# A change to a kernel

A Trainium2 kernel in raw Bass. Each change is traced through the code before it is run; then its result is given, and at the end why.

## The inputs

From the reference program:

~~~python
kernel_name = 'mk_dlrm_tower_d1_rec_r8_5bc315'
~~~

The reference program's inputs, by name, type and shape:

~~~text
r_dense_features: float32 [512, 128]
ids: int32 [512, 26]
tbl_0: float32 [12500, 128]
tbl_1: float32 [1000, 128]
tbl_2: float32 [1250, 128]
tbl_3: float32 [12500, 128]
tbl_4: float32 [125000, 128]
tbl_5: float32 [1250, 128]
tbl_6: float32 [12500, 128]
tbl_7: float32 [12500, 128]
tbl_8: float32 [1250, 128]
tbl_9: float32 [1000, 128]
tbl_10: float32 [1000, 128]
tbl_11: float32 [1000, 128]
tbl_12: float32 [1250, 128]
tbl_13: float32 [1250, 128]
tbl_14: float32 [1250, 128]
tbl_15: float32 [1000, 128]
tbl_16: float32 [1250, 128]
tbl_17: float32 [12500, 128]
tbl_18: float32 [1250, 128]
tbl_19: float32 [1250, 128]
tbl_20: float32 [1250, 128]
tbl_21: float32 [1000, 128]
tbl_22: float32 [1000, 128]
tbl_23: float32 [1250, 128]
tbl_24: float32 [1250, 128]
tbl_25: float32 [1000, 128]
W_top1: float32 [607, 512]
b_top1: float32 [512]
W_top2: float32 [512, 256]
b_top2: float32 [256]
W_top3: float32 [256, 1]
~~~

## The kernel

This version passes the check below. Parts that the changes do not touch are left out, as marked.

~~~python
import concourse.bass as bass
from concourse import mybir
from contextlib import ExitStack
F32 = mybir.dt.float32
F32R = mybir.dt.float32r
I32 = mybir.dt.int32
ACT = mybir.ActivationFunctionType
ALU = mybir.AluOpType
P = 128
B = 512
TILES = B // P
ROWS = [12500, 1000, 1250, 12500, 125000, 1250, 12500, 12500, 1250, 1000, 1000, 1000, 1250,
        1250, 1250, 1000, 1250, 12500, 1250, 1250, 1250, 1000, 1000, 1250, 1250, 1000]
NTAB = len(ROWS)
NF = NTAB + 1
SLOTS = 32
ONE_HOT = [1, 9, 10, 11, 2, 15, 5, 21, 22, 25]
GATHERED = [f for f in range(NTAB) if f not in ONE_HOT]
KP = P
CHUNKS = [-(-ROWS[f] // P) for f in ONE_HOT]
MAXC = max(CHUNKS)
CHUNK0 = [sum(CHUNKS[:i]) for i in range(len(ONE_HOT) + 1)]
NOH, NG = len(ONE_HOT), len(GATHERED)
SLOT_FEATURE = [0] + [f + 1 for f in GATHERED] + [f + 1 for f in ONE_HOT]
GROUPS_AHEAD = 5
UNIT = 32
NCK = B // UNIT
FIRST = 16
PER_GATHER = P // UNIT
GROUP = NG // PER_GATHER
assert FIRST == NG and FIRST // GROUP * UNIT == P
assert GROUP * PER_GATHER == NG and NG * UNIT == B
NG_COL = NF
QUADS = P // 32
Q = P // QUADS
CHUNK_Q = 8
NCH = Q // CHUNK_Q
CUT = 14
BAND, WRAP = 14, 13
NPAIRS = (NF - CUT) * BAND + (CUT - 1) * WRAP
ONE_AT = NPAIRS
KT, KR = 3, -(-(NPAIRS + 1) // 3)
NBAND = KT * KR
WRAP_AT = (NF - CUT) * BAND
assert NPAIRS == NF * (NF - 1) // 2 and KR <= WRAP_AT
def band_pair(n):
    if n < WRAP_AT:
        r, e = divmod(n, BAND)
        return CUT + r, CUT + r - BAND + e
    if n < NPAIRS:
        r, e = divmod(n - WRAP_AT, WRAP)
        return divmod((NF + 1) * r + BAND + 1 + e, NF)
    return None
HALVES, HB = 2, B // 2
# ... lines 55 to 57 left out
OH_RING, IDS_RING, RAW_RING = 8, 4, 3
WARM_UP = 9
def pair_rows_of_w1():
    rows, seen = [], set()
# ... lines 62 to 72 left out
BIAS_ROW = ONE_AT // KR * P + ONE_AT % KR
ACT_CHUNK = [(i, c) for i in range(NOH) for c in ((3, 6) if i % 2 else (4,) if CHUNKS[i] > 8 else (5,))]
DVE_CHUNK = [(i, c) for i in range(NOH) for c in range(CHUNKS[i]) if (i, c) not in ACT_CHUNK]
def chunks_made(chunks, i):
    return len([k for k in chunks if k[0] <= i])
PIECES = [[(0, 4), (4, CHUNKS[0])]] + [[(0, c)] for c in CHUNKS[1:]]
LO_PIECES = [PIECES[0]] + [[(0, 4), (4, 7), (7, 10)] if c > 8 else [(0, 3), (3, 6), (6, 8)] for c in CHUNKS[1:]]
assert all(p[-1][1] == c for p, c in zip(LO_PIECES, CHUNKS))
def pieces_split(pieces, i, c=None):
    return sum(len(p) for p in pieces[:i]) + len([p for p in pieces[i] if c is None or p[0] <= c])
AFTER_TABLE = {2: 0, 3: 1, 4: 2, 5: 3, 7: 4, 9: 5}
W_PIECES = {i: [] for i in range(NOH)}
W_PIECES.update({9: list(range(7))})
W_LOADS = sum(len(k) for k in W_PIECES.values()) + 2
LOOK_ORDER = [("dense",)] + [("group", c) for c in AFTER_TABLE.values()]
LOOK_ORDER += [("group", 6), ("group", 7), ("group", 8), ("turn", 0), ("group", 9), ("group", 10), ("turn", 1)]
LOOK_ORDER += [("group", 11), ("group", 12), ("layer2", 0), ("group", 13), ("turn", 2)]
LOOK_ORDER += [("group", 14), ("group", 15), ("h1", 2), ("group", 16)]
LOOK = {what: n for n, what in enumerate(LOOK_ORDER)}
assert [k[1] for k in LOOK_ORDER if k[0] == "group"] == list(range(NCK + 1))
def look_on_act(what):
    return what[0] == "group"
LOOK_ACT = [w for w in LOOK_ORDER if look_on_act(w)]
LOOK_DVE = [w for w in LOOK_ORDER if not look_on_act(w)]
LATE_ORDER = [("table", i) for i in range(NOH)]
LATE_ORDER += [("layer1", 0, 0), ("layer1", 0, 1), ("rows", 2), ("rows", 3), ("rows", 4)]
LATE = {what: n for n, what in enumerate(LATE_ORDER)}
def late_on_act(what):
    return what[0] == "table" or what in (("rows", 2), ("rows", 4))
LATE_ACT = [w for w in LATE_ORDER if late_on_act(w)]
LATE_DVE = [w for w in LATE_ORDER if not late_on_act(w)]
ROWS_OUT = P
LO_ROW = 32
def build(nc, dense, ids_rows_first, ids_rows, ids_bcast, gathered, padded, w1, w2, b2, w3, out):
    with ExitStack() as ctx:
        def sb(name, shape, dt=F32):
            return ctx.enter_context(nc.sbuf_tensor(name, shape, dt))
        def sem(name):
            return ctx.enter_context(nc.semaphore(name))
        idx_first = sb("idx_first", [P, FIRST], I32)
        idx_parts = sb("idx_parts", [P, 2, NCK * GROUP - FIRST], I32)
        idx = sb("idx", [P, NCK * GROUP], I32)
        ids = sb("ids", [P, IDS_RING, B], I32)
        row0 = {c: sb(f"row_of_partition_{c}", [P, c]) for c in sorted(set(CHUNKS))}
        x_rows = sb("x_rows", [P, TILES, P])
        e_rows = sb("e_rows", [P, GROUPS_AHEAD, GROUP, P])
        table = sb("table", [P, RAW_RING, MAXC, P])
        table_hi = sb("table_hi", [P, 2, MAXC, P], F32R)
        table_lo = sb("table_lo", [P, 2, MAXC, P], F32R)
        onehot = sb("onehot", [P, OH_RING, B], F32R)
        distance = sb("distance", [P, 2, B])
        eT = sb("eT", [P, B, SLOTS])
        x_hi = sb("x_hi", [P, B], F32R)
        x_lo = sb("x_lo", [P, B], F32R)
        dots = sb("dots", [P, 2, NG_COL, Q])
        flip_flat = sb("flip", [P, NG_COL * Q + BAND])
        flip = flip_flat[:, 0:NG_COL * Q].rearrange("p (g q) -> p g q", q=Q)
# ... lines 130 to 140 left out
        w3_sb = sb("w3_sb", [P, H2])
        b2_sb = sb("b2_sb", [LO_ROW + 1, H2])
        b2_rows = sb("b2_rows", [P, H2], F32R)
        bias_rows = sb("bias_rows", [P, P], F32R)
        h1_hi = onehot[:, 0:2, :].rearrange("p a (k b) -> p (a k) b", b=HB)
        h1_lo = onehot[:, 2:4, :].rearrange("p a (k b) -> p (a k) b", b=HB)
        h1_rows = x_rows[:, :, :].rearrange("p t d -> p (t d)")
        y = sb("y", [P, TILES])
        ident = sb("ident", [P, P])
        one_col = sb("one_col", [P, P])
        look = ctx.enter_context(nc.psum_tensor("look", [P, 2, B], F32))
        gram = ctx.enter_context(nc.psum_tensor("gram", [P, 2, CHUNK_Q, P], F32))
        late = ctx.enter_context(nc.psum_tensor("late", [P, 2, B], F32))
# ... lines 154 to 158 left out
        x_in = sem("x_in")
# ... lines 160 to 163 left out
        ident_ready = sem("ident_ready")
# ... lines 165 to 175 left out
        onehot_act = sem("onehot_act")
        onehot_dve = sem("onehot_dve")
        onehot_used = sem("onehot_used")
        look_full = sem("look_full")
        look_act = sem("look_act")
        look_dve = sem("look_dve")
        x_hi_ready = sem("x_hi_ready")
        w_sum = sem("w_sum")
        bias_zero = sem("bias_zero")
        w_hi = sem("w_hi")
        w_lo = sem("w_lo")
        gram_full = sem("gram_full")
        dots_act = sem("dots_act")
        dots_dve = sem("dots_dve")
        late_full = sem("late_full")
        late_act = sem("late_act")
        late_dve = sem("late_dve")
        last_full = sem("last_full")
        band_act = sem("band_act")
        pairs_turned = sem("pairs_turned")
# ... lines 196 to 203 left out
        def wait_look_done(eng, what):
            if look_on_act(what):
                eng.wait_ge(look_act, LOOK_ACT.index(what) + 1)
            else:
                eng.wait_ge(look_dve, LOOK_DVE.index(what) + 1)
        def wait_look_full(eng, what):
            eng.wait_ge(look_full, LOOK[what] + 1)
        def wait_late_done(eng, what):
            if late_on_act(what):
                eng.wait_ge(late_act, LATE_ACT.index(what) + 1)
            else:
                eng.wait_ge(late_dve, LATE_DVE.index(what) + 1)
        def wait_late_full(eng, what):
            eng.wait_ge(late_full, LATE[what] + 1)
        def wait_onehot_free(eng, free):
            if free < 0:
                return
            k = max(a for a in range(NOH) if CHUNK0[a] <= free)
            if free == CHUNK0[k + 1] - 1:
                wait_late_full(eng, ("table", k))
            else:
                eng.wait_ge(onehot_used, free + 1 - k)
        @block.sync
        def _(sp):
            def load_table(i):
                c = CHUNKS[i]
                if i >= RAW_RING:
                    sp.wait_ge(lo_ready, pieces_split(LO_PIECES, i - RAW_RING))
                sp.dma_start(table[0:KP, i % RAW_RING, 0:c, :],
                             padded[i].rearrange("(p c) d -> p c d", c=c)).then_inc(table_in[i % RAW_RING], 16)
            def load_ids(i):
                if i >= IDS_RING:
                    sp.wait_ge(onehot_dve, chunks_made(DVE_CHUNK, i - IDS_RING))
                    sp.wait_ge(onehot_act, chunks_made(ACT_CHUNK, i - IDS_RING))
                sp.dma_start(ids[:, i % IDS_RING, :], ids_bcast[ONE_HOT[i]:ONE_HOT[i] + 1, :].to_broadcast([P, B])
                             ).then_inc(ids_in[i % IDS_RING], 16)
            def load_w(k):
                if k <= K1:
                    sp.dma_start(w1_raw[:, k, :], w1[:, k, :]).then_inc(w_in, 16)
                else:
                    sp.dma_start(w2_raw[:, 2 * (k - K1 - 1):2 * (k - K1), :],
                                 w2[:, 2 * (k - K1 - 1):2 * (k - K1), :]).then_inc(w_in, 16)
            sp.dma_start(table[0:KP, 0, 0:PIECES[0][0][1], :], padded[0].rearrange(
                "(p c) d -> p c d", c=CHUNKS[0])[:, 0:PIECES[0][0][1], :]).then_inc(table0_in[0], 16)
            load_ids(0)
            load_ids(1)
            load_table(1)
            load_ids(2)
            sp.dma_start(idx_parts[:, :, :], ids_rows).then_inc(idx_in, 16)
            for i in range(2, NOH):
                load_table(i)
                if i == 2:
                    sp.dma_start(x_rows[:, :, :], dense.rearrange("(t p) d -> p t d", p=P)).then_inc(x_in, 16)
                if i + 1 < NOH:
                    load_ids(i + 1)
                for k in W_PIECES[i]:
                    load_w(k)
            sp.dma_start(b2_sb[:, :], b2.to_broadcast([LO_ROW + 1, H2])).then_inc(w_in, 16)
            sp.dma_start(w3_sb[:, :], w3.to_broadcast([P, H2])).then_inc(w_in, 16)
            sp.wait_ge(y_ready, TILES - 1)
            sp.dma_start(out, y[:, :]).then_inc(y_out, 16)
            sp.wait_ge(y_out, 16)
        @block.gpsimd
        def _(pool):
            for c in sorted(row0):
                pool.iota(row0[c][:, :], pattern=[[1, c]], base=0, channel_multiplier=c,
                          allow_small_or_imprecise_dtypes=True).then_inc(row0_ready, 1)
            pool.memset(one_col[:, :], 1.0).then_inc(ident_ready, 1)
            pool.wait_ge(ident_ready, 1)
            pool.affine_select(out=ident[:, :], in_=one_col[:, :], compare_op=ALU.is_equal, fill=0.0,
                               base=0, pattern=[[-1, P]], channel_multiplier=1).then_inc(ident_ready, 1)
            pool.wait_ge(idx_first_in, 16)
            for n in range(FIRST):
# ... lines 277 to 281 left out
            for c in range(FIRST // GROUP, NCK):
                if c >= GROUPS_AHEAD:
                    wait_look_full(pool, ("group", c - GROUPS_AHEAD))
                if c * GROUP == FIRST:
                    pool.wait_ge(idx_ready, 1)
# ... lines 287 to 293 left out
        def h1_bank(n):
            if n == 2:
                return look[:, LOOK["h1", n] % 2, :]
            q = CHUNK_Q // 2 if n == 3 else 0
            return gram[:, 4 - n, q:q + N1, :].rearrange("b q n -> b (q n)")
        def straight_pairs():
            return flip_flat[:, CUT * Q:CUT * Q + (NF - CUT) * (Q + 1)].rearrange("p (g e) -> p g e", e=Q + 1)[:, :, 0:BAND]
        def wrapped_pairs():
            return flat[:, BAND + 1:].rearrange("p (g e) -> p g e", e=NF + 1)[:, :, 0:WRAP]
        def rows_for_wrap():
            return flat[:, 0:CUT * NF].rearrange("p (g f) -> p g f", f=NF), flip[:, 0:CUT, 0:NF]
        def band_part(t, start, count, width):
            return band[:, t % 2, start:start + count * width].rearrange("p (g e) -> p g e", e=width)
        def last_turned_bank(k):
            return gram[0:KR, 0 if k == 1 else 1, CHUNK_Q // 2 if k == 2 else 0, :]
        def late_layer2(t):
            if t == 1:
                return gram[:, 0, CHUNK_Q // 2:CHUNK_Q // 2 + H2 // P, :].rearrange("b q n -> b (q n)")
            return look[:, LOOK[("group", NCK) if t == 2 else ("h1", 2)] % 2, 0:H2]
        @block.tensor
        def _(pe):
            def look_bank(what):
                n = LOOK[what]
                if n >= 2:
                    wait_look_done(pe, LOOK_ORDER[n - 2])
                return look[:, n % 2, :]
            def late_bank(what):
                n = LATE[what]
                if n >= 2:
                    wait_late_done(pe, LATE_ORDER[n - 2])
                return late[:, n % 2, :]
            def turn_dense():
                pe.wait_ge(ident_ready, 2)
                pe.wait_ge(x_in, 16)
                bank = look_bank(("dense",))
                for t in range(TILES):
                    last = pe.transpose(bank[:, t * P:(t + 1) * P], x_rows[:, t, :], ident[:, :])
                last.then_inc(look_full, 1)
            def one_hot_product(i):
                bank = late_bank(("table", i))
                for c in range(CHUNKS[i]):
                    if c in [a for a, _ in PIECES[i]]:
                        pe.wait_ge(hi_ready, pieces_split(PIECES, i, c))
                    if c in [a for a, _ in LO_PIECES[i]]:
                        pe.wait_ge(lo_ready, pieces_split(LO_PIECES, i, c))
                    if (i, c) in ACT_CHUNK:
                        pe.wait_ge(onehot_act, ACT_CHUNK.index((i, c)) + 1)
                    else:
                        pe.wait_ge(onehot_dve, DVE_CHUNK.index((i, c)) + 1)
                    hot = onehot[0:KP, (CHUNK0[i] + c) % OH_RING, :]
                    pe.matmul(bank, table_hi[0:KP, i % 2, c, :], hot, start=c == 0, stop=False)
                    last = pe.matmul(bank, table_lo[0:KP, i % 2, c, :], hot, start=False, stop=c == CHUNKS[i] - 1)
                    if c < CHUNKS[i] - 1:
                        last.then_inc(onehot_used, 1)
                last.then_inc(late_full, 1)
            def turn_group(c):
                bank = look_bank(("group", c))
                for k in range(GROUP):
                    n = c * GROUP + k
                    pe.wait_ge(gather_in[n % len(gather_in)], 16 * (n // len(gather_in) + 1))
                    last = pe.transpose(bank[:, k * P:(k + 1) * P], e_rows[:, c % GROUPS_AHEAD, k, :], ident[:, :])
                last.then_inc(look_full, 1)
            def turn_last(half):
                bank = look_bank(("group", NCK - 1 + half))
                for k in range(2):
                    n = (NCK - 1) * GROUP + 2 * half + k
                    pe.wait_ge(gather_in[n % len(gather_in)], 16 * (n // len(gather_in) + 1))
                    last = pe.transpose(bank[:, k * P:(k + 1) * P],
                                        e_rows[:, (NCK - 1) % GROUPS_AHEAD, 2 * half + k, :], ident[:, :])
                last.then_inc(look_full, 1)
            def gram_chunk(n, quads=range(CHUNK_Q)):
                if n == 0:
                    wait_late_done(pe, ("table", NOH - 1))
                    wait_look_done(pe, ("dense",))
                    pe.wait_ge(pads_ready, 1)
                wait_look_done(pe, ("group", max(n, FIRST // GROUP - 1) if quads[0] == 0 else n + 1))
                if n >= 2:
                    pe.wait_ge(dots_act, n - 1)
                    pe.wait_ge(dots_dve, n - 1)
                for q in quads:
                    b = n * UNIT + q * QUADS
                    last = pe.matmul(gram[0:ROWS_OUT, n % 2, q, 0:QUADS * NG_COL],
                                     eT_flat[:, b * SLOTS:b * SLOTS + ROWS_OUT],
                                     eT[:, b:b + QUADS, 0:NG_COL], start=True, stop=True)
                last.then_inc(gram_full, 1)
            def turn_pairs(t):
                bank = look_bank(("turn", t))
                pe.wait_ge(band_ready, 2 * (t + 1))
                for k in range(KT):
                    last = pe.transpose(bank[0:KR, k * P:(k + 1) * P], band[:, t % 2, k * KR:(k + 1) * KR], ident[:, :])
                last.then_inc(look_full, 1)
            def turn_last_pairs(k):
                pe.wait_ge(dots_act, NCK)
                pe.wait_ge(dots_dve, NCK)
                pe.wait_ge(band_ready, 2 * (TILES - 1) + 1)
                if k:
                    pe.wait_ge(band_act, 1)
                pe.transpose(last_turned_bank(k), band[:, (TILES - 1) % 2, k * KR:(k + 1) * KR],
                             ident[:, :]).then_inc(pairs_turned, 1)
            def layer1_out(bank, n):
                return bank[:, (n % 2) * HB:(n % 2 + 1) * HB]
            def layer1_dense(h):
                if h == 0:
                    pe.wait_ge(w_hi, K1)
                    pe.wait_ge(w_lo, K1)
                cols = slice(h * HB, (h + 1) * HB)
                for i in range(2):
                    bank = late_bank(("layer1", h, i))
                    for n in (2 * i, 2 * i + 1):
                        o, rows = layer1_out(bank, n), slice(n * P, (n + 1) * P)
                        pe.matmul(o, w1_hi[:, KT, rows], x_hi[:, cols], start=n % 2 == 0, stop=False,
                                  skip_group_check=True)
                        pe.matmul(o, w1_lo[:, KT, rows], x_hi[:, cols], start=False, stop=False,
                                  skip_group_check=True)
                        pe.matmul(o, w1_hi[:, KT, rows], x_lo[:, cols], start=False, stop=False,
                                  skip_group_check=True)
# ... lines 410 to 426 left out
            def layer2_bank(t):
                if t == 0:
                    return look[:, LOOK["layer2", t] % 2, 0:H2]
                return late_layer2(t)
            def layer2_bias(t):
                if t == 0:
                    look_bank(("layer2", t))
                elif t == 1:
                    pe.wait_ge(dots_act, NCK - 1)
                    pe.wait_ge(dots_dve, NCK - 1)
                else:
                    wait_look_done(pe, ("group", NCK) if t == 2 else ("h1", 2))
                pe.matmul(layer2_bank(t), bias_rows[:, :], b2_rows[:, :], start=True, stop=False)
            def layer2_step(t, k, stop):
                rows = slice(t % 2 * P, (t % 2 + 1) * P)
                pe.matmul(layer2_bank(t), h1_hi[:, k, rows], w2_hi[:, k, :], start=False, stop=False)
                pe.matmul(layer2_bank(t), h1_lo[:, k, rows], w2_hi[:, k, :], start=False, stop=False)
                return pe.matmul(layer2_bank(t), h1_hi[:, k, rows], w2_lo[:, k, :], start=False, stop=stop)
            def layer2_first_half(t):
                if t == 0:
                    pe.wait_ge(w_hi, K1 + N1 + 1)
                    pe.wait_ge(w_lo, K1 + N1 + 1)
                    wait_late_done(pe, ("layer1", 0, 1))
                layer2_bias(t)
                for k in range(N1):
                    last = layer2_step(t, k, k == N1 - 1)
                last.then_inc(look_full if t == 0 else last_full, 1)
            def rows_products(t, bank, weights, units, start=False, stop=False):
                cols, pair_cols = slice(t * P, (t + 1) * P), slice(t % 2 * P, (t % 2 + 1) * P)
# ... lines 456 to 465 left out
            DENSE = [(0, w1_hi, KT), (0, w1_lo, KT), (1, w1_hi, KT)]
# ... lines 467 to 476 left out
            def rows_3(n):
                return late[:, LATE["rows", n] % 2, 0:H1 // 2], slice(H1 // 2, H1) if n == 3 else slice(0, H1 // 2)
            def layer1_rows_3_dense():
                for n in (3, 4):
                    late_bank(("rows", n))
                    bank, units = rows_3(n)
                    rows_products(3, bank, DENSE, units, start=True)
            def layer1_rows_3(k, n):
                bank, units = rows_3(n)
                if k < KT:
                    pe.wait_ge(pT_hi_ready, 3 + k + 1)
                    rows_products(3, bank, [(0, w1_hi, k), (0, w1_lo, k)], units)
                else:
                    pe.wait_ge(pT_lo_ready, KT)
                    rows_products(3, bank, [(1, w1_hi, j) for j in range(KT - 1)], units)
                    rows_products(3, bank, [(1, w1_hi, KT - 1)], units, stop=True).then_inc(late_full, 1)
            def turn_h1(n, ks):
                if n == 2:
                    look_bank(("h1", n))
                bank = h1_bank(n)
                wait_late_done(pe, ("rows", n))
                for k in ks:
                    last = pe.transpose(bank[:, k * P:(k + 1) * P], h1_rows[:, k * P:(k + 1) * P], ident[:, :])
                last.then_inc(look_full if n == 2 else h1_last_full, 1)
            def layer2_rows_2_high(ks):
                rows = slice(0, P)
                if ks[0] == 0:
                    layer2_bias(2)
                    pe.wait_ge(h1_hi_ready, 3)
                for k in ks:
                    pe.matmul(layer2_bank(2), h1_hi[:, k, rows], w2_hi[:, k, :], start=False, stop=False)
                    pe.matmul(layer2_bank(2), h1_hi[:, k, rows], w2_lo[:, k, :], start=False, stop=False)
            def layer2_rows_2_low(ks):
                wait_look_done(pe, ("h1", 2))
                for k in ks:
                    last = pe.matmul(layer2_bank(2), h1_lo[:, k, 0:P], w2_hi[:, k, :], start=False, stop=k == N1 - 1)
                if ks[-1] == N1 - 1:
                    last.then_inc(third_full, 1)
            def layer2_rows_3():
                t = TILES - 1
                rows = slice(t % 2 * P, (t % 2 + 1) * P)
                for n, ks in ((3, (2, 3)), (4, (0, 1))):
# ... lines 519 to 523 left out
                    for k in ks:
                        last = pe.matmul(layer2_bank(t), h1_lo[:, k, rows], w2_hi[:, k, :], start=False,
                                         stop=n == 4 and k == ks[-1])
                last.then_inc(last_full, 1)
            pe.wait_ge(ident_ready, 2)
            for _ in range(WARM_UP):
                pe.matmul(gram[:, 0, 0, :], ident[:, :], ident[:, :], start=True, stop=True)
            for i in range(NOH):
                one_hot_product(i)
                if i in AFTER_TABLE:
                    turn_group(AFTER_TABLE[i])
                if i == 1:
                    turn_dense()
            turn_group(6)
            gram_chunk(0)
            gram_chunk(1)
            gram_chunk(2)
            turn_group(7)
            gram_chunk(3)
            gram_chunk(4)
            turn_group(8)
            gram_chunk(5)
            turn_pairs(0)
            gram_chunk(6)
# ... lines 548 to 562 left out
            turn_pairs(2)
            gram_chunk(13)
            turn_group(14)
            layer1_rows_2()
            turn_last(0)
            gram_chunk(14)
            turn_h1(2, range(N1))
            turn_last(1)
            gram_chunk(15, range(CHUNK_Q // 2))
            gram_chunk(15, range(CHUNK_Q // 2, CHUNK_Q))
            layer1_rows_3_dense()
            layer2_first_half(1)
            layer2_rows_2_high((0, 1))
            turn_last_pairs(0)
            layer2_rows_2_high((2,))
            turn_last_pairs(1)
# ... lines 579 to 593 left out
            layer2_rows_3()
        def dots_copy(copy, t, c, j, a=0, b=CHUNK_Q):
            n = t * NCH + c
            rows = slice(32 * j, min(32 * j + 32, ROWS_OUT))
            q0 = c * CHUNK_Q
            return copy(dots[rows, t % 2, :, q0 + a:q0 + b],
                        gram[rows, n % 2, a:b, j * NG_COL:(j + 1) * NG_COL].rearrange("f q g -> f g q"))
        def turned(t):
            cols = slice(t % 2 * P, (t % 2 + 1) * P)
            src = look[0:KR, LOOK["turn", t] % 2, 0:KT * P].rearrange("p (k j q) -> p k j q", k=KT, j=QUADS)
            return [src] + [x[0:KR, :, cols].rearrange("p k (q j) -> p k j q", j=QUADS) for x in (pT_hi, pT_lo)]
        def last_turned(k):
            return last_turned_bank(k).rearrange("p (j q) -> p j q", j=QUADS)
        def w_piece(k):
            if k < K1:
                return w1_raw[:, k, :], w1_hi[:, k, :], w1_lo[:, k, :]
            return w2_raw[:, k - K1, :], w2_hi[:, k - K1, :], w2_lo[:, k - K1, :]
        @block.scalar
        def _(act):
            def copy(dst, src):
                return act.activation(dst, src, ACT.Copy)
            def split_hi(i):
                if i >= 2:
                    wait_late_full(act, ("table", i - 2))
                for k, (a, c) in enumerate(PIECES[i]):
                    if i == 0:
                        act.wait_ge(table0_in[k], 16)
                    else:
                        act.wait_ge(table_in[i % RAW_RING], 16 * len([j for j in range(1, i + 1) if j % RAW_RING == i % RAW_RING]))
                    copy(table_hi[0:KP, i % 2, a:c, :], table[0:KP, i % RAW_RING, a:c, :]).then_inc(hi_ready, 1)
            def one_hot(i, c):
                n = ACT_CHUNK.index((i, c))
                free = CHUNK0[i] + c - OH_RING
                act.activation(distance[0:KP, n % 2, :], ids[0:KP, i % IDS_RING, :], ACT.Abs,
                               bias=row0[CHUNKS[i]][0:KP, c:c + 1], scale=-1.0).then_inc(distance_ready, 1)
                wait_onehot_free(act, free)
                act.wait_ge(distance_ready, n + 1)
                act.activation(onehot[0:KP, (free + OH_RING) % OH_RING, :], distance[0:KP, n % 2, :], ACT.Relu,
                               bias=1.0, scale=-1.0).then_inc(onehot_act, 1)
            def table_copy(i):
                wait_late_full(act, ("table", i))
                copy(eT[:, :, 1 + NG + i], late[:, LATE["table", i] % 2, :]).then_inc(late_act, 1)
            act.dma_start(idx_first[:, :], ids_rows_first).then_inc(idx_first_in, 16)
            act.dma_start(table[0:KP, 0, PIECES[0][1][0]:, :][:, 0:PIECES[0][1][1] - PIECES[0][1][0], :],
# ... lines 638 to 642 left out
            split_hi(0)
            def group(c):
                wait_look_full(act, ("group", c))
                if c < FIRST // GROUP:
                    copy(eT[:, 0:P, 1 + c * GROUP:1 + (c + 1) * GROUP],
                         look[:, LOOK["group", c] % 2, :].rearrange("d (f b) -> d b f", f=GROUP)).then_inc(look_act, 1)
                    return
                copy(eT[:, c * UNIT:(c + 1) * UNIT, 1:1 + NG],
                     look[:, LOOK["group", c] % 2, :].rearrange("d (f b) -> d b f", f=NG)).then_inc(look_act, 1)
            def early_group(i):
                if i in AFTER_TABLE:
                    group(AFTER_TABLE[i])
            def one_hots(i):
                act.wait_ge(ids_in[i % IDS_RING], 16 * (i // IDS_RING + 1))
                for a, c in ACT_CHUNK:
                    if a == i:
                        one_hot(i, c)
            act.wait_ge(act_warm, 1)
            one_hots(0)
            for i in range(NOH):
                if i + 1 < NOH:
                    split_hi(i + 1)
                if i == 2:
                    wait_look_full(act, ("dense",))
                    bank = look[:, LOOK["dense",] % 2, :]
                    copy(eT[:, :, 0], bank)
                    copy(x_hi[:, :], bank).then_inc(x_hi_ready, 1)
                if i >= 1:
                    table_copy(i - 1)
                early_group(i - 1)
                if i + 1 < NOH:
                    one_hots(i + 1)
            table_copy(NOH - 1)
            early_group(NOH - 1)
            group(6)
            act.wait_ge(w_in, 16 * W_LOADS)
            act.wait_ge(w_sum, 1)
            def dots_chunk(n):
                t, c = divmod(n, NCH)
                if t >= 2 and c == 0:
                    act.wait_ge(flip_ready, t - 1)
                act.wait_ge(gram_full, n + 1)
                dots_copy(copy, t, c, 0)
                dots_copy(copy, t, c, 1).then_inc(dots_act, 1)
            def last_dots():
                for half in range(2):
                    a, b = half * CHUNK_Q // 2, (half + 1) * CHUNK_Q // 2
                    act.wait_ge(gram_full, NCK + half)
                    dots_copy(copy, TILES - 1, NCH - 1, 0, a, b)
                    last = dots_copy(copy, TILES - 1, NCH - 1, 1, a, b)
                last.then_inc(dots_act, 1)
            def wrapped_band():
                act.wait_ge(flat_act, 1)
                copy(band_part(TILES - 1, WRAP_AT, CUT - 1, WRAP), wrapped_pairs()).then_inc(band_act, 1)
            def flat_half():
                act.wait_ge(band_ready, 2 * (TILES - 1))
                act.wait_ge(flip_ready, TILES)
                flat_rows, flip_rows = rows_for_wrap()
                copy(flat_rows, flip_rows).then_inc(flat_act, 1)
            def w_split(k):
                raw, hi, _ = w_piece(k)
                copy(hi, raw).then_inc(w_hi, 1)
            def last_group(half):
                c = NCK - 1 + half
                wait_look_full(act, ("group", c))
                b = (NCK - 1) * UNIT + half * (UNIT // 2)
                copy(eT[:, b:b + UNIT // 2, 1:1 + NG],
                     look[:, LOOK["group", c] % 2, 0:2 * P].rearrange("d (f b) -> d b f", f=NG)).then_inc(look_act, 1)
            def turn_hi(t):
                if t == 2:
                    wait_late_full(act, ("layer1", 0, 1))
                wait_look_full(act, ("turn", t))
                src, hi, _ = turned(t)
                copy(hi, src).then_inc(pT_hi_ready, 1)
            def last_cols(pT, k):
                return pT[0:KR, k, (TILES - 1) % 2 * P:].rearrange("p (q j) -> p j q", j=QUADS)
            def turn_last_hi():
                for k in range(KT):
                    act.wait_ge(pairs_turned, k + 1)
                    copy(last_cols(pT_hi, k), last_turned(k)).then_inc(pT_hi_ready, 1)
            def h1_split():
                for i in range(2):
                    wait_late_full(act, ("layer1", 0, i))
                    act.activation(h1_hi[:, 2 * i:2 * i + 2, :], late[:, LATE["layer1", 0, i] % 2, :].rearrange(
                        "n (k b) -> n k b", k=2), ACT.Relu).then_inc(h1_hi_ready, 1)
            def relu_rows(n, units):
                if n > 2:
                    wait_look_full(act, ("h1", 2))
                wait_late_full(act, ("rows", n))
                act.activation(h1_rows[:, units], late[:, LATE["rows", n] % 2, 0:units.stop - units.start],
                               ACT.Relu).then_inc(late_act, 1)
# ... lines 734 to 746 left out
            w_split(0)
            dots_chunk(1)
            w_split(1)
            dots_chunk(2)
            group(7)
            w_split(2)
            dots_chunk(3)
            w_split(3)
            dots_chunk(4)
            group(8)
            dots_chunk(5)
            turn_hi(0)
            dots_chunk(6)
            group(9)
            dots_chunk(7)
            w_split(4)
# ... lines 763 to 794 left out
        def _(dve):
            copy = dve.tensor_copy
            def split_lo(i, piece):
                a, c = LO_PIECES[i][piece]
                dve.wait_ge(hi_ready, pieces_split(PIECES, i, a))
                dve.tensor_tensor(table_lo[0:KP, i % 2, a:c, :], table[0:KP, i % RAW_RING, a:c, :],
                                  table_hi[0:KP, i % 2, a:c, :].bitcast(F32), ALU.subtract).then_inc(lo_ready, 1)
            def one_hot(i, c):
                n = CHUNK0[i] + c
                wait_onehot_free(dve, n - OH_RING)
                dve.tensor_scalar(onehot[0:KP, n % OH_RING, :], ids[0:KP, i % IDS_RING, :],
                                  row0[CHUNKS[i]][0:KP, c:c + 1], None, ALU.is_equal).then_inc(onehot_dve, 1)
            dve.memset(band[:, :, ONE_AT:], 1.0).then_inc(band_one, 1)
            dve.memset(eT[:, :, NF:SLOTS], 0.0).then_inc(pads_ready, 1)
            dve.wait_ge(row0_ready, len(row0))
            def one_hots(i, mine):
                for c in mine:
                    one_hot(i, c)
# ... lines 813 to 818 left out
            for i in range(NOH):
# ... lines 820 to 826 left out
                    split_lo(i + 1, 1)
                    one_hots(i + 1, mine[-third:])
                    split_lo(i + 1, 2)
                if i == 0:
                    dve.wait_ge(idx_in, 16)
                    dve.tensor_tensor(idx[:, FIRST:], idx_parts[:, 0, :], idx_parts[:, 1, :], ALU.add).then_inc(idx_ready, 1)
                if i == 2:
                    dve.wait_ge(x_hi_ready, 1)
                    dve.tensor_tensor(x_lo[:, :], look[:, LOOK["dense",] % 2, :], x_hi[:, :].bitcast(F32),
                                      ALU.subtract).then_inc(look_dve, 1)
            dve.memset(b2_rows[:, :].bitcast(F32), 0.0).then_inc(bias_zero, 1)
            dve.memset(bias_rows[:, :].bitcast(F32), 0.0).then_inc(bias_zero, 1)
            dve.wait_ge(bias_zero, 2)
            dve.memset(bias_rows[0:1, :].bitcast(F32), 1.0).then_inc(bias_zero, 1)
            dve.memset(bias_rows[LO_ROW:LO_ROW + 1, :].bitcast(F32), 1.0).then_inc(bias_zero, 1)
            dve.wait_ge(w_in, 16 * W_LOADS)
            dve.tensor_tensor(w1_raw[:, KT, :], w1_raw[:, KT, :], w1_raw[:, KT + 1, :], ALU.add
                              ).then_inc(w_sum, 1)
            def dots_chunk(n):
                t, c = divmod(n, NCH)
                dve.wait_ge(gram_full, n + 1)
                dots_copy(copy, t, c, 2)
                dots_copy(copy, t, c, 3).then_inc(dots_dve, 1)
            def w_split(k):
                raw, hi, lo = w_piece(k)
                dve.wait_ge(w_hi, k + 1)
                dve.tensor_tensor(lo, raw, hi.bitcast(F32), ALU.subtract).then_inc(w_lo, 1)
            def flip_tile(t):
                if t >= 2:
                    wait_look_full(dve, ("turn", t - 2))
                dve.wait_ge(dots_act, (t + 1) * NCH)
                dve.wait_ge(dots_dve, (t + 1) * NCH)
                dve.transpose(flip[:, :, :], dots[:, t % 2, :, :]).then_inc(flip_ready, 1)
                dve.wait_ge(flip_ready, t + 1)
                flat_rows, flip_rows = rows_for_wrap()
                copy(flat_rows, flip_rows).then_inc(flat_ready, 1)
                copy(band_part(t, 0, NF - CUT, BAND), straight_pairs()).then_inc(band_ready, 1)
                dve.wait_ge(flat_ready, t + 1)
                copy(band_part(t, WRAP_AT, CUT - 1, WRAP), wrapped_pairs()).then_inc(band_ready, 1)
            def last_dots(half):
                a, b = half * CHUNK_Q // 2, (half + 1) * CHUNK_Q // 2
                dve.wait_ge(gram_full, NCK + half)
                dots_copy(copy, TILES - 1, NCH - 1, 2, a, b)
                last = dots_copy(copy, TILES - 1, NCH - 1, 3, a, b)
                if half:
                    last.then_inc(dots_dve, 1)
            def flip_last_tile():
                t = TILES - 1
                wait_look_full(dve, ("turn", t - 2))
                dve.wait_ge(dots_act, NCK)
                dve.wait_ge(dots_dve, NCK)
                dve.transpose(flip[:, 0:CUT, :], dots[:, t % 2, 0:CUT, :]).then_inc(flip_ready, 1)
                dve.transpose(flip[:, CUT:, :], dots[:, t % 2, CUT:, :]).then_inc(flip_ready, 1)
                dve.wait_ge(flip_ready, TILES + 1)
                copy(band_part(t, 0, NF - CUT, BAND), straight_pairs()).then_inc(band_ready, 1)
            def turn_lo(t):
                dve.wait_ge(pT_hi_ready, t + 1)
                src, hi, lo = turned(t)
                dve.tensor_tensor(lo, src, hi.bitcast(F32), ALU.subtract).then_inc(look_dve, 1)
            def last_cols(pT, k):
                return pT[0:KR, k, (TILES - 1) % 2 * P:].rearrange("p (q j) -> p j q", j=QUADS)
            def turn_last_lo():
                for k in range(KT):
                    dve.wait_ge(pT_hi_ready, 3 + k + 1)
                    dve.tensor_tensor(last_cols(pT_lo, k), last_turned(k), last_cols(pT_hi, k).bitcast(F32),
                                      ALU.subtract).then_inc(pT_lo_ready, 1)
            def relu_rows_3():
                wait_look_full(dve, ("h1", 2))
                wait_late_full(dve, ("rows", 3))
                dve.tensor_scalar(h1_rows[:, H1 // 2:], late[:, LATE["rows", 3] % 2, 0:H1 // 2], 0.0, None, ALU.max
                                  ).then_inc(late_dve, 1)
            def h1_rows_rest(n, ks):
                t = min(n, TILES - 1)
                cols = slice(t % 2 * P, (t % 2 + 1) * P)
                dve.wait_ge(h1_hi_ready, n + 1)
                dve.tensor_tensor(h1_lo[:, ks, cols],
                                  h1_bank(n).rearrange("n (k b) -> n k b", k=N1)[:, ks, :],
                                  h1_hi[:, ks, cols].bitcast(F32), ALU.subtract
                                  ).then_inc(look_dve if n == 2 else h1_last_lo, 1)
            def h1_rest(h):
                for i in range(2):
                    dve.wait_ge(h1_hi_ready, 2 * h + i + 1)
                    rows = slice(2 * i, 2 * i + 2)
                    dve.scalar_tensor_tensor(out=h1_lo[:, rows, :],
                                             in0=late[:, LATE["layer1", h, i] % 2, :].rearrange(
                                                 "n (k b) -> n k b", k=2),
                                             scalar=0.0, in1=h1_hi[:, rows, :].bitcast(F32),
                                             op0=ALU.max, op1=ALU.subtract).then_inc(late_dve, 1)
            def layer3(t):
                if t == 0:
# ... lines 917 to 924 left out
                done = dve.scalar_tensor_tensor(out=bank, in0=bank, scalar=0.0, in1=w3_sb[:, :],
                                                op0=ALU.max, op1=ALU.mult, accum_out=y[:, t:t + 1])
                done.then_inc(y_ready if t else look_dve, 1)
            dots_chunk(0)
            w_split(0)
            dots_chunk(1)
            w_split(1)
            dots_chunk(2)
            w_split(2)
            dots_chunk(3)
            flip_tile(0)
            dots_chunk(4)
            w_split(3)
            dots_chunk(5)
            turn_lo(0)
            dots_chunk(6)
# ... lines 941 to 973 left out
def kernel(**inputs):
# ... lines 975 to 977 left out
    ids = np.ascontiguousarray(inputs["ids"])
# ... lines 979 to 986 left out
    w1_rows[K1 * P:] = w1[P + npairs:]
    last = (NCK - 1) * UNIT
    bases = np.cumsum([0] + [ROWS[f] for f in GATHERED])[:NG]
    order = ids[:, GATHERED].reshape(NCK, UNIT, GROUP, PER_GATHER).transpose(3, 1, 0, 2).reshape(P, NCK * GROUP)
    starts = np.broadcast_to(bases.reshape(1, GROUP, PER_GATHER, 1), (NCK, GROUP, PER_GATHER, UNIT))
    starts = starts.transpose(2, 3, 0, 1).reshape(P, NCK * GROUP).astype(ids.dtype)
    order, starts = np.array(order), np.array(starts)
    order[:, -GROUP:] = ids[last:, GATHERED].reshape(2, UNIT // 2, 2, NG // 2).transpose(3, 1, 0, 2).reshape(P, GROUP)
    starts[:, -GROUP:] = np.broadcast_to(bases.reshape(2, NG // 2).T[:, None, None, :],
                                         (NG // 2, UNIT // 2, 2, 2)).reshape(P, GROUP)
    arrays = {
        "dense": np.ascontiguousarray(inputs["r_dense_features"]),
        "ids_rows_first": np.ascontiguousarray(ids[:P, GATHERED]),
        "ids_rows": np.ascontiguousarray(np.stack([order[:, FIRST:], starts[:, FIRST:]], axis=1)),
        "ids_bcast": np.ascontiguousarray(ids.T),
        "w1": np.ascontiguousarray(w1_rows.reshape(K1 + 1, P, H1).transpose(1, 0, 2)),
        "w2": np.ascontiguousarray(np.asarray(inputs["W_top2"]).reshape(N1, P, H2).transpose(1, 0, 2)),
        "b2": np.ascontiguousarray(np.asarray(inputs["b_top2"]).reshape(1, H2)),
        "w3": np.ascontiguousarray(np.asarray(inputs["W_top3"]).reshape(1, H2)),
    }
    arrays["gathered"] = np.concatenate([np.asarray(inputs[f"tbl_{f}"]) for f in GATHERED], axis=0)
    for f, c in zip(ONE_HOT, CHUNKS):
        rows = np.asarray(inputs[f"tbl_{f}"])
# ... lines 1010 to 1012 left out
    ap = {name: nc.dram_tensor(f"in_{name}", a.shape, mybir.dt.from_np(a.dtype), kind="ExternalInput").ap()
          for name, a in arrays.items()}
    out = nc.dram_tensor("out_y", (P, TILES), F32, kind="ExternalOutput").ap()
# ... lines 1016 to 1020 left out
~~~

## The check

Each version is built for the chip and then run in the instruction-level simulator with its race detector on. The run must end, and the outputs must be finite and agree with the reference within bounds. A version can fail by a data race, a semaphore race, a deadlock, NaN or inf, wrong values, a read of memory that it has not written, or a refusal by the build. The simulator fills memory that was never written with NaN and refuses most reads of bytes that still belong to an earlier tile.

## Change 1, to the kernel above

~~~diff
--- before.py
+++ after.py
@@ -84,7 +84,7 @@
 W_PIECES = {i: [] for i in range(NOH)}
 W_PIECES.update({9: list(range(7))})
 W_LOADS = sum(len(k) for k in W_PIECES.values()) + 2
-LOOK_ORDER = [("dense",)] + [("group", c) for c in AFTER_TABLE.values()]
+LOOK_ORDER = [("group", c) for c in AFTER_TABLE.values()]
 LOOK_ORDER += [("group", 6), ("group", 7), ("group", 8), ("turn", 0), ("group", 9), ("group", 10), ("turn", 1)]
 LOOK_ORDER += [("group", 11), ("group", 12), ("layer2", 0), ("group", 13), ("turn", 2)]
 LOOK_ORDER += [("group", 14), ("group", 15), ("h1", 2), ("group", 16)]
@@ -101,7 +101,7 @@
     return what[0] == "table" or what in (("rows", 2), ("rows", 4))
 LATE_ACT = [w for w in LATE_ORDER if late_on_act(w)]
 LATE_DVE = [w for w in LATE_ORDER if not late_on_act(w)]
-ROWS_OUT = P
+ROWS_OUT = (QUADS - 1) * SLOTS + NF
 LO_ROW = 32
 def build(nc, dense, ids_rows_first, ids_rows, ids_bcast, gathered, padded, w1, w2, b2, w3, out):
     with ExitStack() as ctx:
@@ -114,7 +114,7 @@
         idx = sb("idx", [P, NCK * GROUP], I32)
         ids = sb("ids", [P, IDS_RING, B], I32)
         row0 = {c: sb(f"row_of_partition_{c}", [P, c]) for c in sorted(set(CHUNKS))}
-        x_rows = sb("x_rows", [P, TILES, P])
+        x_T = sb("x_T", [P, B])
         e_rows = sb("e_rows", [P, GROUPS_AHEAD, GROUP, P])
         table = sb("table", [P, RAW_RING, MAXC, P])
         table_hi = sb("table_hi", [P, 2, MAXC, P], F32R)
@@ -144,7 +144,7 @@
         bias_rows = sb("bias_rows", [P, P], F32R)
         h1_hi = onehot[:, 0:2, :].rearrange("p a (k b) -> p (a k) b", b=HB)
         h1_lo = onehot[:, 2:4, :].rearrange("p a (k b) -> p (a k) b", b=HB)
-        h1_rows = x_rows[:, :, :].rearrange("p t d -> p (t d)")
+        h1_rows = x_T
         y = sb("y", [P, TILES])
         ident = sb("ident", [P, P])
         one_col = sb("one_col", [P, P])
@@ -179,13 +179,16 @@
         look_full = sem("look_full")
         look_act = sem("look_act")
         look_dve = sem("look_dve")
+        x_ready = sem("x_ready")
         x_hi_ready = sem("x_hi_ready")
+        x_lo_ready = sem("x_lo_ready")
         w_sum = sem("w_sum")
         bias_zero = sem("bias_zero")
         w_hi = sem("w_hi")
         w_lo = sem("w_lo")
         gram_full = sem("gram_full")
         dots_act = sem("dots_act")
+        dots_zero = sem("dots_zero")
         dots_dve = sem("dots_dve")
         late_full = sem("late_full")
         late_act = sem("late_act")
@@ -253,7 +256,7 @@
             for i in range(2, NOH):
                 load_table(i)
                 if i == 2:
-                    sp.dma_start(x_rows[:, :, :], dense.rearrange("(t p) d -> p t d", p=P)).then_inc(x_in, 16)
+                    sp.dma_start(x_T[:, :], dense).then_inc(x_in, 16)
                 if i + 1 < NOH:
                     load_ids(i + 1)
                 for k in W_PIECES[i]:
@@ -322,13 +325,6 @@
                 if n >= 2:
                     wait_late_done(pe, LATE_ORDER[n - 2])
                 return late[:, n % 2, :]
-            def turn_dense():
-                pe.wait_ge(ident_ready, 2)
-                pe.wait_ge(x_in, 16)
-                bank = look_bank(("dense",))
-                for t in range(TILES):
-                    last = pe.transpose(bank[:, t * P:(t + 1) * P], x_rows[:, t, :], ident[:, :])
-                last.then_inc(look_full, 1)
             def one_hot_product(i):
                 bank = late_bank(("table", i))
                 for c in range(CHUNKS[i]):
@@ -360,13 +356,17 @@
                     pe.wait_ge(gather_in[n % len(gather_in)], 16 * (n // len(gather_in) + 1))
                     last = pe.transpose(bank[:, k * P:(k + 1) * P],
                                         e_rows[:, (NCK - 1) % GROUPS_AHEAD, 2 * half + k, :], ident[:, :])
-                last.then_inc(look_full, 1)
+                    if half or k:
+                        last.then_inc(look_full, 1)
             def gram_chunk(n, quads=range(CHUNK_Q)):
                 if n == 0:
                     wait_late_done(pe, ("table", NOH - 1))
-                    wait_look_done(pe, ("dense",))
+                    pe.wait_ge(x_ready, 1)
                     pe.wait_ge(pads_ready, 1)
-                wait_look_done(pe, ("group", max(n, FIRST // GROUP - 1) if quads[0] == 0 else n + 1))
+                if quads[0] <= CHUNK_Q // 2:
+                    wait_look_done(pe, ("group", max(n, FIRST // GROUP - 1) if quads[0] == 0 else n + 1))
+                else:
+                    pe.wait_ge(look_act, LOOK_ACT.index(("group", n + 1)) + 2)
                 if n >= 2:
                     pe.wait_ge(dots_act, n - 1)
                     pe.wait_ge(dots_dve, n - 1)
@@ -394,6 +394,8 @@
                 return bank[:, (n % 2) * HB:(n % 2 + 1) * HB]
             def layer1_dense(h):
                 if h == 0:
+                    pe.wait_ge(x_hi_ready, 1)
+                    pe.wait_ge(x_lo_ready, 1)
                     pe.wait_ge(w_hi, K1)
                     pe.wait_ge(w_lo, K1)
                 cols = slice(h * HB, (h + 1) * HB)
@@ -532,8 +534,6 @@
                 one_hot_product(i)
                 if i in AFTER_TABLE:
                     turn_group(AFTER_TABLE[i])
-                if i == 1:
-                    turn_dense()
             turn_group(6)
             gram_chunk(0)
             gram_chunk(1)
@@ -569,7 +569,8 @@
             turn_h1(2, range(N1))
             turn_last(1)
             gram_chunk(15, range(CHUNK_Q // 2))
-            gram_chunk(15, range(CHUNK_Q // 2, CHUNK_Q))
+            gram_chunk(15, range(4, 6))
+            gram_chunk(15, range(6, 8))
             layer1_rows_3_dense()
             layer2_first_half(1)
             layer2_rows_2_high((0, 1))
@@ -663,10 +664,8 @@
                 if i + 1 < NOH:
                     split_hi(i + 1)
                 if i == 2:
-                    wait_look_full(act, ("dense",))
-                    bank = look[:, LOOK["dense",] % 2, :]
-                    copy(eT[:, :, 0], bank)
-                    copy(x_hi[:, :], bank).then_inc(x_hi_ready, 1)
+                    act.wait_ge(x_in, 16)
+                    copy(eT[:, :, 0], x_T[:, :]).then_inc(x_ready, 1)
                 if i >= 1:
                     table_copy(i - 1)
                 early_group(i - 1)
@@ -687,7 +686,7 @@
             def last_dots():
                 for half in range(2):
                     a, b = half * CHUNK_Q // 2, (half + 1) * CHUNK_Q // 2
-                    act.wait_ge(gram_full, NCK + half)
+                    act.wait_ge(gram_full, NCK + 2 * half)
                     dots_copy(copy, TILES - 1, NCH - 1, 0, a, b)
                     last = dots_copy(copy, TILES - 1, NCH - 1, 1, a, b)
                 last.then_inc(dots_act, 1)
@@ -704,10 +703,15 @@
                 copy(hi, raw).then_inc(w_hi, 1)
             def last_group(half):
                 c = NCK - 1 + half
+                b = (NCK - 1) * UNIT + half * (UNIT // 2)
+                bank = look[:, LOOK["group", c] % 2, 0:2 * P].rearrange("d (k f b) -> d k b f", k=2, f=NG)
                 wait_look_full(act, ("group", c))
-                b = (NCK - 1) * UNIT + half * (UNIT // 2)
-                copy(eT[:, b:b + UNIT // 2, 1:1 + NG],
-                     look[:, LOOK["group", c] % 2, 0:2 * P].rearrange("d (f b) -> d b f", f=NG)).then_inc(look_act, 1)
+                if half == 0:
+                    copy(eT[:, b:b + UNIT // 2, 1:1 + NG].rearrange("d (k b) f -> d k b f", k=2), bank).then_inc(look_act, 1)
+                else:
+                    copy(eT[:, b:b + UNIT // 4, 1:1 + NG], bank[:, 0]).then_inc(look_act, 1)
+                    act.wait_ge(look_full, LOOK["group", c] + 2)
+                    copy(eT[:, b + UNIT // 4:b + UNIT // 2, 1:1 + NG], bank[:, 1]).then_inc(look_act, 1)
             def turn_hi(t):
                 if t == 2:
                     wait_late_full(act, ("layer1", 0, 1))
@@ -750,6 +754,7 @@
             dots_chunk(2)
             group(7)
             w_split(2)
+            copy(x_hi[:, :], x_T[:, :]).then_inc(x_hi_ready, 1)
             dots_chunk(3)
             w_split(3)
             dots_chunk(4)
@@ -830,15 +835,13 @@
                 if i == 0:
                     dve.wait_ge(idx_in, 16)
                     dve.tensor_tensor(idx[:, FIRST:], idx_parts[:, 0, :], idx_parts[:, 1, :], ALU.add).then_inc(idx_ready, 1)
-                if i == 2:
-                    dve.wait_ge(x_hi_ready, 1)
-                    dve.tensor_tensor(x_lo[:, :], look[:, LOOK["dense",] % 2, :], x_hi[:, :].bitcast(F32),
-                                      ALU.subtract).then_inc(look_dve, 1)
             dve.memset(b2_rows[:, :].bitcast(F32), 0.0).then_inc(bias_zero, 1)
             dve.memset(bias_rows[:, :].bitcast(F32), 0.0).then_inc(bias_zero, 1)
             dve.wait_ge(bias_zero, 2)
             dve.memset(bias_rows[0:1, :].bitcast(F32), 1.0).then_inc(bias_zero, 1)
             dve.memset(bias_rows[LO_ROW:LO_ROW + 1, :].bitcast(F32), 1.0).then_inc(bias_zero, 1)
+            dve.memset(dots[(QUADS - 1) * SLOTS:, :, :, :], 0.0).then_inc(dots_zero, 1)
+            dve.wait_ge(dots_zero, 1)
             dve.wait_ge(w_in, 16 * W_LOADS)
             dve.tensor_tensor(w1_raw[:, KT, :], w1_raw[:, KT, :], w1_raw[:, KT + 1, :], ALU.add
                               ).then_inc(w_sum, 1)
@@ -865,7 +868,7 @@
                 copy(band_part(t, WRAP_AT, CUT - 1, WRAP), wrapped_pairs()).then_inc(band_ready, 1)
             def last_dots(half):
                 a, b = half * CHUNK_Q // 2, (half + 1) * CHUNK_Q // 2
-                dve.wait_ge(gram_full, NCK + half)
+                dve.wait_ge(gram_full, NCK + 2 * half)
                 dots_copy(copy, TILES - 1, NCH - 1, 2, a, b)
                 last = dots_copy(copy, TILES - 1, NCH - 1, 3, a, b)
                 if half:
@@ -931,6 +934,8 @@
             w_split(1)
             dots_chunk(2)
             w_split(2)
+            dve.wait_ge(x_hi_ready, 1)
+            dve.tensor_tensor(x_lo[:, :], x_T[:, :], x_hi[:, :].bitcast(F32), ALU.subtract).then_inc(x_lo_ready, 1)
             dots_chunk(3)
             flip_tile(0)
             dots_chunk(4)
@@ -991,11 +996,10 @@
     starts = np.broadcast_to(bases.reshape(1, GROUP, PER_GATHER, 1), (NCK, GROUP, PER_GATHER, UNIT))
     starts = starts.transpose(2, 3, 0, 1).reshape(P, NCK * GROUP).astype(ids.dtype)
     order, starts = np.array(order), np.array(starts)
-    order[:, -GROUP:] = ids[last:, GATHERED].reshape(2, UNIT // 2, 2, NG // 2).transpose(3, 1, 0, 2).reshape(P, GROUP)
-    starts[:, -GROUP:] = np.broadcast_to(bases.reshape(2, NG // 2).T[:, None, None, :],
-                                         (NG // 2, UNIT // 2, 2, 2)).reshape(P, GROUP)
+    order[:, -GROUP:] = ids[last:, GATHERED].reshape(GROUP, UNIT // GROUP, NG).transpose(2, 1, 0).reshape(P, GROUP)
+    starts[:, -GROUP:] = np.broadcast_to(bases[:, None, None], (NG, UNIT // GROUP, GROUP)).reshape(P, GROUP)
     arrays = {
-        "dense": np.ascontiguousarray(inputs["r_dense_features"]),
+        "dense": np.ascontiguousarray(np.asarray(inputs["r_dense_features"]).T),
         "ids_rows_first": np.ascontiguousarray(ids[:P, GATHERED]),
         "ids_rows": np.ascontiguousarray(np.stack([order[:, FIRST:], starts[:, FIRST:]], axis=1)),
         "ids_bcast": np.ascontiguousarray(ids.T),
~~~

### Trace

1. Hunks in order.
 - `LOOK_ORDER` loses `("dense",)`, so every later `look` index drops by one.
 - `ROWS_OUT` falls from 128 to 3*32+27 = 123.
 - `x_rows` becomes `x_T` [128, 512], and `h1_rows` aliases it.
 - Semaphores `x_ready`, `x_lo_ready` and `dots_zero` are new.
 - The dense DMA lands already transposed; `turn_dense` and its call go.
 - `turn_last` increments `look_full` after each transpose when `half` is 1.
 - `gram_chunk` gets new waits, and chunk 15 runs as quads 0-3, 4-5 and 6-7.
 - `layer1_dense` waits for `x_hi_ready` and `x_lo_ready`.
 - ACT fills `eT[:, :, 0]` from `x_T`, and `x_hi` later; DVE makes `x_lo` later.
 - `last_dots` on both engines waits for `NCK + 2 * half`.
 - `last_group` is re-laid out, and its second half is two copies.
 - DVE zeroes `dots[96:]`.
 - The host changes `order`, `starts` and `dense`.

2. Does the index shift break the two `look` banks? Groups 0-8 are now 0-8, turn 0 is 9, groups 9 and 10 are 10 and 11, turn 1 is 12, groups 11 and 12 are 13 and 14, layer2 is 15, group 13 is 16, turn 2 is 17, groups 14 and 15 are 18 and 19, h1 is 20, group 16 is 21. PE's printed order agrees at both ends. Group 2 waits for `LOOK_ORDER[0]`, group 0; group 16 waits for group 15, `look_act` 16. `LOOK_DVE` lost its first entry together with the `look_dve` increment of the old `x_lo`, so turn 0 is now done at 1. Parities come from `LOOK` everywhere, so `late_layer2(2)` follows group 16 into bank 1 and `late_layer2(3)` follows h1 into bank 0. This count holds.

3. Is `x_T` written before its reads and free before its reuse? Host `dense` is [128, 512], the shape of `x_T[:, :]`. ACT has `act.wait_ge(x_in, 16)` before `copy(eT[:, :, 0], x_T[:, :]).then_inc(x_ready, 1)`; the `x_hi` copy is later on the same queue. DVE waits for `x_hi_ready` and then writes `x_lo`. The first printed PE reader of `x_hi` and `x_lo`, `layer1_dense(0)`, waits for both at 1. Reuse as `h1_rows` starts with `relu_rows(2)` after `late_full` of rows 2; PE raises that behind its wait on `x_lo_ready`, hence after the last read of `x_T`. The body of `layer1_rows_2` is left out, but `LATE_ORDER` puts it after layer1. Closed.

4. Can the moved `x_hi` copy deadlock? ACT reaches it after `group(7)` and `w_split(2)`. PE's `turn_group(7)` follows `gram_chunk(2)`, which needs both dots counts at 1. DVE meets `x_hi_ready` after `dots_chunk(2)`, so `gram_chunk(4)`, needing 3, is not starved. No cycle appears.

5. Do 123 rows leave unwritten data for the DVE transpose? For j = 3, `dots_copy` writes partitions 96:123. The 5 others are zeroed in both ring halves by `dve.memset(dots[(QUADS - 1) * SLOTS:, :, :, :], 0.0)`, and `dve.wait_ge(dots_zero, 1)` precedes DVE's first `dots_chunk`. ACT's copies cover partitions 0-63 only. Start partition 96 with 32 partitions is an ordinary operand. Needed rows have f < 27, and 96+26 = 122 is the last. Closed.

6. Does the host layout match the last group? `reshape(4, 8, 16).transpose(2, 1, 0)` gives partition p = f*8+b and column g, for batch row 480+8g+b. After the transpose, column k*128+f*8+b of the bank is (k, f, b), as `"d (k f b) -> d k b f"` reads it. `starts` repeats `bases[f]` over b and g. Half 0 writes eT rows 480-495; half 1 writes 496-503 and then 504-511. The patterns have three free dims at most. Values agree.

7. Are the chunk 15 counts right? Quads 0-3 wait for `look_act` 16; quads 4-5 have `quads[0] <= 4` and wait for group 16, 17; quads 6-7 wait for 16+2 = 18. `gram_full` reaches 16, 17 and 18. `last_dots` waits for 16 and 18, so quads 4-7, one PSUM bank (4*128*4 = 2048 bytes), are read only after both writes there. `layer2_bias(2)` waits only for 17 although the second ACT copy raises 18; PE has already passed the wait for 18 in the quads 6-7 call. Closed by queue order of the waits.

8. What orders the first copy of `last_group(1)` against PE's second transpose? PE runs
`last = pe.transpose(bank[:, k * P:(k + 1) * P], ...)` with `if half or k: last.then_inc(look_full, 1)`.
For half 1, k = 0 writes columns 0-127 and takes `look_full` from 21 to 22; k = 1 writes columns 128-255 and takes it to 23. Between them PE waits only on `gather_in` for n = 63. ACT's `wait_look_full(act, ("group", 16))` passes at 22, and `copy(eT[:, b:b + UNIT // 4, 1:1 + NG], bank[:, 0])` then reads columns 0-127.

9. Are those two places in different banks? `look` is [128, 2, 512] F32, so one index is 2048 bytes, exactly one bank. LOOK 21 is bank 1 for both transposes. ACT reads partitions 0-127 of bank 1 and PE writes partitions 0-127 of bank 1: every quadrant coincides. The Trainium skill, "PSUM — Partial Sum Buffer", says that two engines on one bank and quadrant collide even at disjoint columns, and that the hardware does not arbitrate. Disjoint columns therefore do not close it.

10. Does another line order the pair? The transpose k = 1 has no wait on `look_act`; the wait for 17 is in the later `gram_chunk(15, range(4, 6))`. ACT's wait for `LOOK["group", c] + 2` = 23 comes after the first copy and guards only the second. Neither the read before the write nor the write before the read is enforced. Previously one increment followed both transposes, so the copy saw a quiet bank. The narrower split creates an open bank conflict.

11. Weighing: layout, counts, zeroing and `x_T` lifetimes hold. The pair in steps 8-10 has no ordering on any schedule, and the time overlap is likely, since ACT is released while the next transpose is due at once if its gather has landed. A data race through a PSUM bank conflict on `look` bank 1 is forecast. The remaining doubt is whether a late gather or timing hides it from the detector.

Verdict before the run: it fails with a data race (chance of passing: 23 in 100).

### Result

The version failed with a data race.

~~~text
PsumBankConflict: PSUM bank conflict (core 0): Activation READ(look) and the earlier PE WRITE(look) both use PSUM bank 1, partitions 0-31, and nothing orders them: the earlier instruction is PE instruction #447 and engine Activation is only synchronized with PE instructions through #446.
Prior Instruction I-1044 :  PE Matmult wait:S[gather_in3]>=64 out=[dt.float32@look_set+640:[[1024, 128], [1, 128]]] in=[dt.float32@ident_set:[[128, 128], [1, 128]], dt.float32@e_rows_set+384:[[2560, 128], [1, 128]]] start_tensor_calc=True stop_tensor_calc=True is_transpose=True tile_size=(128, 128) tile_position=(0, 0)  update:S[look_full]++1
Current Instruction I-1401 : ACT Activation wait:S[look_full]>=22 out=[dt.float32@eT_set+15873:[[16384, 128], [32, 8], [1, 16]]] in=[dt.float32@look_set+512:[[1024, 128], [1, 8], [8, 16]], 0, 1, 0] func=ActivationFunctionType.Copy  update:S[look_act]++1
~~~

## Trying a fix

Steps 8 to 10 found this. PE #447 (I-1044, `look_set+640`) is transpose k = 1; ACT I-1401 (`look_set+512`, `look_full` >= 22) is the first copy, synchronized only through #446. The early increment needs another bank for k = 1; `late` bank 1 awaits rows 3.

~~~diff
--- before.py
+++ after.py
@@ -355,6 +355,6 @@
                     n = (NCK - 1) * GROUP + 2 * half + k
                     pe.wait_ge(gather_in[n % len(gather_in)], 16 * (n // len(gather_in) + 1))
-                    last = pe.transpose(bank[:, k * P:(k + 1) * P],
-                                        e_rows[:, (NCK - 1) % GROUPS_AHEAD, 2 * half + k, :], ident[:, :])
+                    dst = late_bank(("rows", 3))[:, 0:P] if half and k else bank[:, k * P:(k + 1) * P]
+                    last = pe.transpose(dst, e_rows[:, (NCK - 1) % GROUPS_AHEAD, 2 * half + k, :], ident[:, :])
                     if half or k:
                         last.then_inc(look_full, 1)
@@ -712,5 +712,6 @@
                     copy(eT[:, b:b + UNIT // 4, 1:1 + NG], bank[:, 0]).then_inc(look_act, 1)
                     act.wait_ge(look_full, LOOK["group", c] + 2)
-                    copy(eT[:, b + UNIT // 4:b + UNIT // 2, 1:1 + NG], bank[:, 1]).then_inc(look_act, 1)
+                    copy(eT[:, b + UNIT // 4:b + UNIT // 2, 1:1 + NG],
+                         late[:, LATE["rows", 3] % 2, 0:P].rearrange("d (f b) -> d b f", f=NG)).then_inc(look_act, 1)
             def turn_hi(t):
                 if t == 2:
~~~

ACT's first copy keeps `look` bank 1 while PE writes `late` bank 1. `late_bank` waits for DVE's last read of layer1, itself behind ACT's. ACT reads the new place at `look_full` 23, and PE passes `look_act` 18 before the rows 3 products overwrite it. Counts and space stay unchanged. The remaining risk is a left-out user of `late` bank 1, unlikely given `LATE_ORDER`, or a second fault hidden by this one. Chance of passing: 86 in 100.

The patched version passed the check.

The run confirms that with transpose k = 1 in `late` bank 1 the conflict is gone and no other failure shows; the patched version was not run on a chip. The patch cures the fault and keeps the early first copy. It gives up no part of the change: the wait inside `late_bank` is the one the rows 3 products make later anyway. The two hunks were only tested together. Another bank was not the only cure, as the try has it: a PE wait for `look_act` 17 before transpose k = 1 of half 1 would also order the pair and keep the early increment, but that transpose would then come after the copy (not run).

## Why change 1 failed

The deciding rule comes from the Trainium skill's PSUM page: two engines on one bank and quadrant at once collide even at disjoint columns.

In the kernel given first, one `look_full` increment followed both transposes, so ACT's copy came after them.

A chip would be harmed whenever the accesses overlap: the same page reports `PSUM_COLLISION` and wrong reads (not run).

The trace in hindsight. The forecast was right, and steps 8-10 decided it. The result settles the doubt in step 11 whether a late gather or timing hides the conflict: the checker reported missing order. The patched version keeps the host layout, the 123 rows and the `x_T` reuse, and its run showed no fault in them. Step 3 leaned partly on the left-out body of `layer1_rows_2` and said so.

To carry over. When one increment after several PE writes into a PSUM bank is split so that a reader starts after the first, check whether the remaining writes fall in the same bank and quadrant with no wait that orders them against the read; disjoint columns do not separate them.
